# A change to a kernel

A Trainium2 kernel in raw Bass. Each change is traced through the code before it is run; then its result is given, and at the end why.

## The inputs

From the reference program:

~~~python
kernel_name = 'mk_macaron_d1_jaxref_r4_59a0f5'
~~~

The reference program's inputs, by name, type and shape:

~~~text
L0_attn_x: float32 [8, 1024, 256]
L0_attn_W: float32 [256, 256]
L0_attn_k_norm_w: float32 [16]
L0_attn_o_norm_w: float32 [256]
L0_attn_o_norm_b: float32 [256]
L0_attn_eta_raw: float32 [16]
L0_attn_lam_logit: float32 [16]
L0_ffn_wf: float32 [256, 256]
L0_ffn_uf: float32 [256, 256]
L0_ffn_bf: float32 [256]
L0_ffn_wi: float32 [256, 256]
L0_ffn_ui: float32 [256, 256]
L0_ffn_bi: float32 [256]
L0_ffn_wc: float32 [256, 256]
L0_ffn_uc: float32 [256, 256]
L0_ffn_bc: float32 [256]
L0_ffn_wo: float32 [256, 256]
L0_ffn_uo: float32 [256, 256]
L0_ffn_bo: float32 [256]
L0_ffn_in_c: float32 [256]
~~~

## The kernel

This version passes the check below. Parts that the changes do not touch are left out, as marked.

~~~python
from contextlib import ExitStack
import concourse.bass as bass
from concourse import mybir
F32 = mybir.dt.float32
I32 = mybir.dt.int32
ALU = mybir.AluOpType
ACT = mybir.ActivationFunctionType
AX = mybir.AxisListType
P = 128
B, L, D, H = 8, 1024, 256, 16
HD = D // H
KT = D // P
NB = L // P
C = 16
Q = 4
SETS = 4
LS = P // SETS
CHUNKS = L // 32
LN_EPS = 1e-5
RMS_EPS = 1.1920928955078125e-07
MAGIC = float(0x5F3759DF)
WF, WI, WC, WO, WS, UF, UI, UC, UO = range(9)
class Link:
    def __init__(self, eng, sem, base):
        self.eng, self.sem, self.at = eng, sem, base
    def __call__(self, ins):
        ins.then_inc(self.sem, 1)
        self.at = self.at + 1
        return self.at
    def wait(self):
        self.eng.wait_ge(self.sem, self.at)
    def wait_pos(self):
        wait_pos(self.eng, self.sem, self.at)
RSQRT_OPS = 11
LN_OPS = RSQRT_OPS + 1
def rsqrt(eng, link, y, x, a, src, eps, scale, ops):
    for k in ops:
        if k == 0:
            ins = eng.tensor_scalar(x, src, scale, eps, ALU.mult, ALU.add)
        elif k == 1:
            ins = eng.tensor_scalar(y.bitcast(I32), x.bitcast(I32), -0.5, MAGIC, ALU.mult, ALU.add)
        elif k % 3 == 2:
            ins = eng.tensor_tensor(a, y, y, ALU.mult)
        elif k % 3 == 0:
            ins = eng.scalar_tensor_tensor(out=a, in0=a, scalar=-0.5, in1=x, op0=ALU.mult, op1=ALU.mult)
        else:
            ins = eng.scalar_tensor_tensor(out=y, in0=a, scalar=1.5, in1=y, op0=ALU.add, op1=ALU.mult)
        link(ins)
        if k < ops[-1]:
            link.wait()
class LayerNorm:
    def __init__(self, stats, name, sem):
        self.x, self.a, self.rs, self.nm = (stats[:, k, :] for k in range(4))
        self.found, self.applied = sem(f"{name}_found"), sem(f"{name}_applied")
        self.bn_done = sem(f"{name}_bn_done")
    def stats_bn(self, dve, n, src, stats):
        link = Link(dve, self.bn_done, 16 * n)
        for b in range(8):
            link(dve.bn_stats(stats[:, b, 0:6], src[:, b, :]))
    def coefficients_bn(self, dve, n, stats):
        link = Link(dve, self.bn_done, 16 * n + 8)
        link.wait()
        for b in range(8):
            link(dve.bn_aggr(stats[:, b, 6:8], stats[:, b, 0:6]))
        link.wait()
        wait_pos(dve, self.applied, 8 * n)
        link = Link(dve, self.found, n * LN_OPS)
        rsqrt(dve, link, self.rs, self.x, self.a, stats[:, :, 7], LN_EPS, 1.0, range(RSQRT_OPS))
        link.wait()
        link(dve.scalar_tensor_tensor(out=self.nm, in0=stats[:, :, 6], scalar=-1.0, in1=self.rs,
                                      op0=ALU.mult, op1=ALU.mult))
    def apply(self, act, n, dst, src, tiles):
        act.wait_ge(self.found, (n + 1) * LN_OPS)
        for b in tiles:
            act.activation(dst[:, b, :], src[:, b, :], ACT.Identity, bias=self.nm[:, b:b + 1],
                           scale=self.rs[:, b:b + 1]).then_inc(self.applied, 1)
class Block:
    def __init__(self, n):
        self.n, self.p = n, n % 2
        self.real = 0 <= n < NB
        self.reuses = n >= 2
        self.landed = 16 * (n // 2 + 1)
        self.quarters_landed = 4 * self.landed
    def ahead(self, d):
        return Block(self.n + d)
def wait_pos(eng, sem, value):
    if value > 0:
        eng.wait_ge(sem, value)
class Bank:
    def __init__(self, k, ps, sem):
        self.ps, self.full, self.read = ps, sem(f"bank{k}_full"), sem(f"bank{k}_read")
PERIOD = {0: ([(2, "g3")], [(1, "ln2")]),
          1: ([(3, "ta4"), (2, "gt0")], [(2, "gt1"), (3, "ta5"), (2, "inv1"), (1, "apply")]),
          2: ([(1, "lt0"), (3, "ta6")], [(1, "lt1"), (2, "al"), (1, "square"), (2, "inv2")]),
          3: ([(3, "ta7"), (1, "v01")], [(1, "v23"), (2, "inv3"), (1, "sums")]),
          4: ([(2, "tt0")], [(2, "tt1"), (1, "rms"), (1, "key")]),
          5: ([(2, "ta0")], [(1, "keys"), (2, "ta1"), (-1, "ln1")]),
          6: ([(1, "kt0"), (2, "ta2")], [(1, "kt1"), (1, "km0"), (-1, "lc1")]),
          7: ([(1, "g0"), (-1, "ap0")], [(1, "g1"), (1, "km1"), (-1, "ap1")])}
LAST_GRAM, LAST_UNIT = [(1, "g2")], [(2, "ta3")]
GRAMS = ("g0", "g1", "g2", "g3")
UNITS = tuple(f"ta{m}" for m in range(8))
HOPS = 2 * CHUNKS
TILE = 8
SOLO = 6
JOIN = TILE * SOLO
FIRST_HOP = JOIN + 1
SECOND = TILE * NB
AT_POST = TILE
END = SECOND + TILE * NB + 3
def hop_at(i):
    s = i - FIRST_HOP
    return s if 0 <= s < HOPS else None
def pair_of(name):
    return (0, 1) if name.endswith("0") else (2, 3)
def fill_table():
    table, counts, turn, behind_hop, ahead_of_hop = {}, [0] * 8, {}, {}, {}
    last_hop = None
    def put(bank, *key):
        table[key] = (bank, counts[bank])
        counts[bank] += 1
        if bank >= 4:
            behind_hop[key] = last_hop
    def singles(banks, *keys):
        for key in keys:
            k = turn.get(banks, 0)
            put(banks[k % len(banks)], *key)
            turn[banks] = k + 1
    def pairs(banks, *keys):
        for key in keys:
            for par in range(2):
                put(banks[par], *key, par)
    def four(name, n, js=range(4)):
        return [(name, n, j) for j in js]
    def piece(name, n):
        if not 0 <= n < NB:
            return
        if name[:2] in ("gt", "tt", "lt", "kt"):
            singles((4, 5), *four(name[:2], n, pair_of(name)))
        elif name == "al":
            singles((4, 5), ("al", n))
        elif name in ("v01", "v23"):
            singles((4, 5), *four("v", n, (0, 1) if name == "v01" else (2, 3)))
        elif name in GRAMS:
            pairs((6, 7), ("g", n, int(name[1])))
        elif name in UNITS:
            m = int(name[2])
            put(6 + m % 2, "ta", n, m)
    singles((4, 5), *four("fr1", 0))
    for b in range(SOLO):
        for t in range(TILE):
            if t == 0 and b > 0:
                singles((4, 5), *four("fr1", b, (2, 3)))
            for behind, name in PERIOD[t][0]:
                piece(name, b - behind)
            if (b, t) == (0, 4):
                singles((4, 5), ("tab", 0))
            for behind, name in PERIOD[t][1]:
                piece(name, b - behind)
        for behind, name in LAST_GRAM:
            piece(name, b - behind)
        singles((4, 5), *four("fr1", b + 1, (0, 1)))
        for behind, name in LAST_UNIT:
            piece(name, b - behind)
        singles((4, 5), ("ct1", b))
    for i in range(JOIN, END):
        b, t = divmod(i, TILE)
        n = b - NB
        if t == 0 and n < NB:
            singles((4, 5) if i == JOIN else (2,), *four(*(("fr1", b) if n < 0 else ("fr2", n)), (2, 3)))
        if hop_at(i) is not None:
            last_hop = hop_at(i)
            ahead_of_hop[last_hop] = list(counts)
        for behind, name in PERIOD[t][0] + PERIOD[t][1] + (LAST_GRAM if t == TILE - 1 else []):
            piece(name, b - behind)
        if t == TILE - 1:
            if n + 1 < NB:
                singles((4, 5), *four(*(("fr1", b + 1) if n + 1 < 0 else ("fr2", n + 1)), (0, 1)))
            for behind, name in LAST_UNIT:
                piece(name, b - behind)
            if n < NB:
                singles((2,), ("ct1", b) if n < 0 else ("ct2", n))
    return table, behind_hop, ahead_of_hop
def build(nc, x, weights, cols, rows, lanes, out):
    ctx = ExitStack()
    with ctx:
        def sb(name, shape):
            return ctx.enter_context(nc.sbuf_tensor(name, shape, F32))[:]
        def sem(name):
            return ctx.enter_context(nc.semaphore(name))
        x1_d = nc.dram_tensor("x1_scratch", (NB, P, B, D), F32).ap()
        xs_d = nc.dram_tensor("xs_scratch", (CHUNKS, P, LS * 32), F32).ap()
        kg_d = nc.dram_tensor("kg_scratch", (NB, P, 2 * P * HD), F32).ap()
        e_d = nc.dram_tensor("e_scratch", (2, P, P * HD), F32).ap()
        alpha_d = nc.dram_tensor("alpha_scratch", (NB, P, P), F32).ap()
# ... lines 196 to 217 left out
        alpha_l = sb("alpha_l", [P, P])
        rms = sb("rms", [P, P])
        BD = B * D
        io = sb("ffn_rows", [P, 4 * BD])
        def rows_of(k):
            return io[:, k * BD:(k + 1) * BD].rearrange("p (b d) -> p b d", b=B)
        def cols_of(v):
            return v.rearrange("p (k b c) -> p k b c", k=KT, b=B)
        xn, xt = rows_of(0), [rows_of(2), rows_of(3)]
        xn_flat = io[:, 0:BD]
        gates = [sb(f"gates{q}", [P, 3, D]) for q in range(2)]
# ... lines 229 to 241 left out
        key_rows = sb("key_rows", [P, BD])
# ... lines 243 to 250 left out
        psum = ctx.enter_context(nc.psum_tensor("ps", [P, 8 * 512], F32))[:]
        ps = [psum[:, 512 * k:512 * k + 512] for k in range(8)]
        bank = [Bank(k, ps[k], sem) for k in range(8)]
        FILL, BEHIND_HOP, AHEAD_OF_HOP = fill_table()
        z_done = sem("p2_z_done")
        def refill(pe, *key):
            k, o = FILL[key]
            wait_pos(pe, bank[k].read, o)
            if BEHIND_HOP.get(key) is not None:
                pe.wait_ge(z_done, SETS * min(BEHIND_HOP[key] + 1, HOPS - 1))
            return bank[k]
        def filled(eng, *key):
            k, o = FILL[key]
            eng.wait_ge(bank[k].full, o + 1)
            return bank[k]
        def emptied(eng, *key):
            k, o = FILL[key]
            eng.wait_ge(bank[k].read, o + 1)
        def by_turns(name):
            return [sem(f"{name}{p}") for p in range(2)]
        x_in = by_turns("p1_x_in")
        GATES = [(w, u, j * D + m * P, m) for w, u, j in ((WF, UF, 0), (WI, UI, 1)) for m in range(KT)]
        CAND = [(WC, UC, m * P, m) for m in range(KT)]
        XMM = [(0, w, col, m, k) for w, _, col, m in GATES for k in range(KT)] + \
              [(1, w, col, m, k) for w, _, col, m in CAND for k in range(KT)]
        CMM = [(0, u, col, m, k) for _, u, col, m in GATES for k in range(KT)] + \
              [(1, u, col, m, k) for _, u, col, m in CAND for k in range(KT)]
        NX, FI = len(XMM), len(GATES) * KT
        class Ffn:
            def __init__(self, tag, fr, ct, hs, solo, stats, xnT):
                self.fr, self.ct, self.hs = fr, ct, hs
                self.solo, self.xnT = solo, xnT
                self.ln = LayerNorm(stats, f"{tag}_ln", sem)
                self.fi_full, self.fi_read = sem(f"{tag}_fi_full"), sem(f"{tag}_fi_read")
                self.g_full, self.g_read = sem(f"{tag}_g_full"), sem(f"{tag}_g_read")
                self.products, self.c_done = sem(f"{tag}_fc_ig"), sem(f"{tag}_c_done")
                self.h_full = sem(f"{tag}_h_full")
                self.h_read, self.h_act, self.x_done = sem(f"{tag}_h_read"), sem(f"{tag}_h_act"), sem(f"{tag}_x_done")
            def fi_b(self, b):
                return [ps[0], ps[1]] if b.n < self.solo else [ps[0]]
            def g_b(self, b):
                return [ps[2], ps[3]] if b.n < self.solo else [ps[1]]
            def h_b(self, b):
                return [ps[0], ps[2], ps[1], ps[3]] if b.n < self.solo else [ps[0], ps[1], ps[0], ps[1]]
            def freed(self, b, t):
                return (3, 5)[t] if b.n < self.solo else 5
            def pe_front(self, pe, b, fills):
                for j in fills:
                    r, k = j // 2, j % 2
                    pe.wait_ge(self.ln.applied, 8 * b.n + 4 * r + 4)
                    dst = refill(pe, self.fr, b.n, j)
                    for e in range(4):
                        mm = pe.transpose(dst.ps[:, e * P:(e + 1) * P], xn[:, 4 * r + e, k * P:(k + 1) * P], ident)
                    mm.then_inc(dst.full, 1)
            def act_front(self, act, b, fills):
                for j in fills:
                    r, k = j // 2, j % 2
                    if j in (0, 2):
                        wait_pos(act, self.h_full, 4 * (b.n - len(self.xnT)) + 2 + j)
                    src = filled(act, self.fr, b.n, j)
                    act.copy(self.xnT[b.n % len(self.xnT)][:, k, 4 * r:4 * r + 4, :],
                             src.ps.rearrange("p (r c) -> p r c", r=4)).then_inc(src.read, 1)
            def act_apply(self, act, b, tiles):
                if b.n > 0:
                    filled(act, self.fr, b.n - 1, 3)
                self.ln.apply(act, b.n, xn, xt[b.p], tiles)
            def pe_step(self, pe, b, t, lo=0, hi=2 * NX):
                fi_b, g_b = self.fi_b(b), self.g_b(b)
# ... lines 319 to 321 left out
                for x in range(lo, hi):
# ... lines 323 to 325 left out
                    if x == 0:
# ... lines 327 to 329 left out
                        if t < turns:
                            wait_pos(pe, self.h_read, 5 * (b.n - 1) + self.freed(b, t))
                        else:
                            pe.wait_ge(self.fi_read, 8 * b.n + t - turns + 1)
                    if x == FI and t > 0:
                        wait_pos(pe, self.g_read, 8 * b.n + t - turns + 1)
                    if x == NX:
                        pe.wait_ge(self.c_done, 8 * b.n + t)
                    rhs = self.xnT[b.n % len(self.xnT)][:, k, t, :] if x < NX else cst[:, k * P:(k + 1) * P]
                    mm = pe.matmul(banks[g][:, col:col + P], wt[:, w, k, m * P:(m + 1) * P], rhs,
                                   start=(x in (0, FI)), stop=(k == KT - 1 and (t == 0 or x >= NX)),
                                   skip_group_check=True)
                    last = x + (NX if t == 0 else 0)
                    if last in (NX + FI - 1, 2 * NX - 1):
                        mm.then_inc(full[g], 1)
            def act_step(self, act, b, t, parts=(0, 1)):
                q = t % 2
                fi_b, g_b = self.fi_b(b), self.g_b(b)
                fi, gb = fi_b[t % len(fi_b)], g_b[t % len(g_b)]
                bias = bias0 if t == 0 else colv
                if 0 in parts:
                    act.wait_ge(self.fi_full, 8 * b.n + t + 1)
# ... lines 352 to 364 left out
            def dve_step(self, dve, b, t, parts=(0, 1)):
                q = t % 2
                if 0 in parts:
                    dve.wait_ge(self.fi_read, 8 * b.n + t + 1)
                    if t == 0:
                        for m in range(KT):
                            a = dve.tensor_scalar(fc[:, m * P:(m + 1) * P], gates[q][:, 0, m * P:(m + 1) * P],
                                                  colv[:, 3, m:m + 1], None, ALU.mult)
                    else:
                        dve.wait_ge(self.c_done, 8 * b.n + t)
                        a = dve.tensor_tensor(fc, gates[q][:, 0, :], cst, ALU.mult)
# ... lines 376 to 381 left out
            def pe_cterm(self, pe, b):
                pe.wait_ge(self.c_done, 8 * b.n + 8)
                dst = refill(pe, self.ct, b.n)
                for k in range(KT):
                    mm = pe.matmul(dst.ps[:, 0:D], cst[:, k * P:(k + 1) * P], wt[:, UO, k, :],
                                   start=(k == 0), stop=(k == KT - 1))
                mm.then_inc(dst.full, 1)
            def pe_h(self, pe, b, j):
                if j == 0:
                    pe.wait_ge(self.fi_read, 8 * b.n + 8)
                h_b = self.h_b(b)
                if h_b[j] is self.g_b(b)[-1]:
                    pe.wait_ge(self.g_read, 8 * b.n + 8)
                if j >= 2 and h_b[j] is h_b[j - 2]:
                    pe.wait_ge(self.h_read, 5 * b.n + j)
                for e in range(2):
                    for k in range(KT):
                        mm = pe.matmul(h_b[j][:, e * D:(e + 1) * D], self.xnT[b.n % len(self.xnT)][:, k, 2 * j + e, :], wt[:, WO, k, :],
                                       start=(e == 0 and k == 0), stop=(k == KT - 1), skip_group_check=True)
                mm.then_inc(self.h_full, 1)
            def dve_cterm(self, dve, b):
                src = filled(dve, self.ct, b.n)
                wait_pos(dve, self.h_read, 5 * b.n)
                dve.tensor_tensor(cterm, src.ps[:, 0:D], rowv[:, 0, :], ALU.add).then_inc(src.read, 1)
            def dve_h(self, dve, b, j):
                dve.wait_ge(self.h_full, 4 * b.n + j + 1)
                emptied(dve, self.ct, b.n)
                wait_pos(dve, self.x_done, 4 * b.n + j + 1 - len(self.hs))
                dve.tensor_tensor(self.hs[j % len(self.hs)], self.h_b(b)[j].rearrange("p (e d) -> p e d", e=2),
                                  cterm.unsqueeze(1).to_broadcast([P, 2, D]), ALU.add).then_inc(self.h_read, 2 if j == 0 else 1)
            def act_h(self, act, b, j):
                act.wait_ge(self.h_read, 5 * b.n + j + 2)
                h = self.hs[j % len(self.hs)]
                act.activation(h, h, ACT.Tanh).then_inc(self.h_act, 1)
            def dve_x(self, dve, b, j):
                dve.wait_ge(self.h_act, 4 * b.n + j + 1)
                v = xt[b.p][:, 2 * j:2 * j + 2, :]
                dve.scalar_tensor_tensor(out=v, in0=self.hs[j % len(self.hs)], scalar=0.5, in1=v,
                                         op0=ALU.mult, op1=ALU.add).then_inc(self.x_done, 1)
        ff = Ffn("f1", "fr1", "ct1", hs, SOLO, stats_buf[0], [cols_of(io[:, BD:2 * BD])])
        x_out = by_turns("p1_x_out")
        kg_out, xs_stored, alpha_out = sem("p1_kg_out"), sem("p1_xs_stored"), sem("p1_alpha_out")
        ln2 = LayerNorm(stats_buf[1], "p1_ln2", sem)
        sq_done, ms_done, key_done, kg_done, halves, g_half, solved = (
            sem(f"p1_{k}") for k in ("sq_done", "ms_done", "key_done", "kg_done", "halves", "g_half", "solved"))
        KEY_OPS, KG_OPS = 2, 4
        MS_OPS = 1 + RSQRT_OPS
        SOLVE = 2 + 2 * (C - 2)
        xn2 = key_rows.rearrange("p (b d) -> p b d", b=B)
        xn2T = key_cols.rearrange("p (k b c) -> p k b c", k=KT, b=B)
        keyT = key_cols.rearrange("p (g t) -> p g t", t=P)
        keyTm = key_half.rearrange("p (e g t) -> p e g t", e=2, t=P)
        invT = inv_cols.rearrange("p (l w) -> p l w", w=2 * C)
        gram = key_rows.rearrange("p (l i) -> p l i", i=C)
        xs_rows = xs_out.rearrange("p (r t k) -> p r k t", r=2, t=32)
        inv4 = inv.rearrange("p (n j i) -> p n j i", j=C, i=C)
        def by_head(v):
            return v.rearrange("p (g d) -> p g d", d=HD)
        def kv_of(n):
            return kv[n % 2].rearrange("p (l w) -> p l w", w=2 * HD)
        def gram_of(f, par):
            gh, pp = f // 2, f % 2
            v = gram.rearrange("p (g r e) i -> p g r e i", r=4, e=2)
            return v[:, 8 * gh:8 * gh + 8, 2 * pp + par, :, :]
        def fills_of(name):
            return (0, 1) if name.endswith("01") else (2, 3)
        def prep_dve(dve, n, name):
            b = Block(n)
            link = Link(dve, ms_done, n * MS_OPS)
            if name == "ln2":
                dve.wait_ge(ff.x_done, 4 * (n + 1))
                ln2.stats_bn(dve, n, xt[b.p], bn_buf[0])
                ln2.coefficients_bn(dve, n, bn_buf[0])
            elif name == "ln1":
                dve.wait_ge(x_in[b.p], b.quarters_landed)
                ff.ln.stats_bn(dve, n, xt[b.p], bn_buf[3])
            elif name == "lc1":
                ff.ln.coefficients_bn(dve, n, bn_buf[3])
            elif name == "sums":
                dve.wait_ge(sq_done, n + 1)
                wait_pos(dve, key_done, KEY_OPS * n)
                link(dve.tensor_reduce(rms, by_head(key_half), AX.X, ALU.add))
            elif name == "rms":
                dve.wait_ge(ff.x_done, 4 * (n + 1))
                link = Link(dve, ms_done, n * MS_OPS + 1)
                link.wait()
                rsqrt(dve, link, rms, rms_x, rms_a, rms, RMS_EPS, 1.0 / HD, range(RSQRT_OPS))
            elif name == "key":
                dve.wait_ge(ms_done, (n + 1) * MS_OPS)
                filled(dve, "lt", n, 3)
                dve.wait_ge(sq_done, n + 1)
                dve.tensor_tensor(by_head(key_rows), by_head(key_rows), rms.unsqueeze(2).to_broadcast([P, P, HD]), ALU.mult).then_inc(key_done, 1)
            elif name == "keys":
                dve.wait_ge(key_done, KEY_OPS * n + 1)
                if n >= 2:
                    filled(dve, "ta", n - 2, 6)
                    filled(dve, "ta", n - 2, 7)
                dve.tensor_tensor(kv_of(n).rearrange("p (b h) w -> p b h w", h=H)[:, :, :, 0:HD], key_rows.rearrange("p (b h d) -> p b h d", h=H, d=HD),
                                  lam_tok.unsqueeze(1).unsqueeze(3).to_broadcast([P, B, H, HD]), ALU.mult).then_inc(key_done, 1)
            elif name in ("km0", "km1"):
                gh = int(name[2])
                emptied(dve, "kt", n, 2)
                emptied(dve, "kt", n, 3)
                if gh == 0:
                    dve.wait_ge(ms_done, n * MS_OPS + 1)
                else:
                    filled(dve, "g", n, 1, 0)
                    filled(dve, "g", n, 1, 1)
                for e in range(2):
                    dve.tensor_scalar(keyTm[:, e, :, :], keyT[:, 8 * gh:8 * gh + 8, :], w_mask[:, e:e + 1], None, ALU.mult).then_inc(halves, 1)
            elif name in GRAMS:
                f = int(name[1])
                for par in range(2):
                    dve.wait_ge(g_half, 8 * n + 2 * f + par + 1)
                    src = filled(dve, "g", n, f, par)
                    dve.scalar_tensor_tensor(out=gram_of(f, par),
                                             in0=src.ps.rearrange("p (g e i) -> p g e i", e=2, i=2 * C)[:, :, :, C:2 * C],
                                             scalar=mask[:, 1:2], in1=gram_of(f, par),
                                             op0=ALU.mult, op1=ALU.add).then_inc(src.read, 1)
        def prep_pool(pool, n, name):
            if name == "keys":
                wait_pos(pool, kg_out, 64 * n)
                pool.wait_ge(key_done, KEY_OPS * n + 1)
                for r in range(KG_OPS):
                    pool.tensor_tensor(kg_rows.rearrange("p (b h w) -> p b h w", h=H, w=2 * HD)[:, 2 * r:2 * r + 2, :, 0:HD],
                                       key_rows.rearrange("p (b h d) -> p b h d", h=H, d=HD)[:, 2 * r:2 * r + 2, :, :],
                                       g_tok.unsqueeze(1).unsqueeze(3).to_broadcast([P, 2, H, HD]), ALU.mult).then_inc(kg_done, 1)
        def prep_pe(pe, n, name):
            if name in ("lt0", "lt1"):
                if name == "lt0":
                    pe.wait_ge(ln2.applied, 8 * n + 4)
                else:
                    pe.wait_ge(ln2.applied, 8 * n + 8)
                for j in pair_of(name):
                    r, k = j // 2, j % 2
                    dst = refill(pe, "lt", n, j)
                    for e in range(4):
                        mm = pe.transpose(dst.ps[:, e * P:(e + 1) * P], xn2[:, 4 * r + e, k * P:(k + 1) * P], ident)
                    mm.then_inc(dst.full, 1)
            elif name in ("v01", "v23"):
                for j in fills_of(name):
                    if j == 0:
                        emptied(pe, "lt", n, 2)
                        emptied(pe, "lt", n, 3)
                    dst = refill(pe, "v", n, j)
                    for e in range(2):
                        for k in range(KT):
                            mm = pe.matmul(dst.ps[:, e * D:(e + 1) * D], xn2T[:, k, 2 * j + e, :], wt[:, WS, k, :],
                                           start=(e == 0 and k == 0), stop=(k == KT - 1), skip_group_check=True)
                    mm.then_inc(dst.full, 1)
            elif name in ("kt0", "kt1"):
                if name == "kt0":
                    pe.wait_ge(key_done, KEY_OPS * n + 1)
                for j in pair_of(name):
                    dst = refill(pe, "kt", n, j)
                    for e in range(4):
                        mm = pe.transpose(dst.ps[:, e * P:(e + 1) * P], key_rows[:, (4 * j + e) * P:(4 * j + e + 1) * P], ident)
                    mm.then_inc(dst.full, 1)
            elif name in GRAMS:
                gram_pe(pe, n, int(name[1]))
        def gram_pe(pe, n, f):
            gh, pp = f // 2, f % 2
            pe.wait_ge(halves, 4 * n + 2 * gh + 2)
            dst = [refill(pe, "g", n, f, par) for par in range(2)]
            mm = [None, None]
            for g in range(8):
                for q in range(Q):
                    for par in range(2):
                        row = slice(32 * (2 * pp + par), 32 * (2 * pp + par) + 32)
                        tok = slice(32 * q, 32 * q + 32)
                        mm[par] = pe.matmul(dst[par].ps[tok, 64 * g:64 * g + 64].rearrange("p (e i) -> p e i", e=2),
                                            keyT[row, 8 * gh + g, tok], keyTm[row, :, g, tok],
                                            start=True, stop=True, skip_group_check=True)
            for par in range(2):
                mm[par].then_inc(dst[par].full, 1)
        def prep_act(act, n, name):
            b = Block(n)
            if name == "apply":
                if n > 0:
                    filled(act, "gt", n - 1, 3)
                ln2.apply(act, n, xn2, xt[b.p], range(8))
            elif name in ("ap0", "ap1"):
                ff.act_apply(act, b, range(4 * int(name[2]), 4 * int(name[2]) + 4))
            elif name in ("lt0", "lt1"):
                for j in pair_of(name):
                    r, k = j // 2, j % 2
                    src = filled(act, "lt", n, j)
                    act.copy(xn2T[:, k, 4 * r:4 * r + 4, :], src.ps.rearrange("p (r c) -> p r c", r=4)).then_inc(src.read, 1)
            elif name == "square":
                act.activation(key_half, key_rows, ACT.Square).then_inc(sq_done, 1)
            elif name in ("v01", "v23"):
                for j in fills_of(name):
                    src = filled(act, "v", n, j)
                    if j == 0 and n >= 2:
                        filled(act, "ta", n - 2, 6)
                        filled(act, "ta", n - 2, 7)
                    act.copy(kv_of(n)[:, 32 * j:32 * j + 32, HD:2 * HD], by_head(src.ps)).then_inc(src.read, 1)
            elif name in ("kt0", "kt1"):
                for j in pair_of(name):
                    src = filled(act, "kt", n, j)
                    act.copy(keyT[:, 4 * j:4 * j + 4, :], src.ps.rearrange("p (g t) -> p g t", t=P)).then_inc(src.read, 1)
            elif name in GRAMS:
                f = int(name[1])
                if f == 0:
                    act.wait_ge(key_done, KEY_OPS * (n + 1))
                    act.wait_ge(kg_done, KG_OPS * (n + 1))
                for par in range(2):
                    src = filled(act, "g", n, f, par)
                    act.activation(gram_of(f, par), src.ps.rearrange("p (g e i) -> p g e i", e=2, i=2 * C)[:, :, :, 0:C],
                                   ACT.Copy, scale=mask[:, 0:1]).then_inc(g_half, 1)
        INV = {"inv1": range(C - 2, 10, -1), "inv2": range(10, 4, -1), "inv3": range(4, 0, -1)}
        def diagonal(v):
            return v.rearrange("p n j i -> p n (j i)")[:, :, 0:C * C:C + 1]
        def invT_of(a, j):
            return invT.rearrange("p l w -> p w l")[:, C * a + 4 * j:C * a + 4 * j + 4, :]
        def xs_of(m):
            kh, par = m // 2 % 2, m % 2
            return xs_rows[:, par, 16 * kh:16 * kh + 16, :]
        def solve_dve(dve, n, name):
            base = n * SOLVE
            if name in ("gt0", "gt1"):
                for j in pair_of(name):
                    src = filled(dve, "gt", n, j)
                    dve.tensor_tensor(inv.rearrange("p (n j i) -> p i n j", j=C, i=C)[:, 4 * j:4 * j + 4, :, :],
                                      src.ps.rearrange("p (i n j) -> p i n j", i=4, j=C),
                                      mt.rearrange("p j i -> p i j")[:, 4 * j:4 * j + 4, :].unsqueeze(2).to_broadcast([P, 4, 8, C]),
                                      ALU.mult).then_inc(src.read, 1)
            if name == "gt1":
                link = Link(dve, solved, base)
                emptied(dve, "gt", n, 2)
                emptied(dve, "gt", n, 3)
                link(dve.tensor_scalar(alpha_l.rearrange("p (n i) -> p n i", i=C), diagonal(inv4), sc[:, 3:4], 1.0, ALU.mult, ALU.add))
                link.wait()
                link(dve.memset(diagonal(inv4), 1.0))
            for m in INV.get(name, ()):
                link = Link(dve, solved, base + 2 + 2 * (C - 2 - m))
                w = C - 1 - m
                v = prod[:, 0:8 * m * w].rearrange("p (n j i) -> p n j i", n=8, i=w)
                link.wait()
                link(dve.tensor_tensor(v, inv4[:, :, 0:m, m:m + 1].to_broadcast([P, 8, m, w]),
                                       inv4[:, :, m:m + 1, m + 1:C].to_broadcast([P, 8, m, w]), ALU.mult))
                link.wait()
                link(dve.tensor_tensor(inv4[:, :, 0:m, m + 1:C], inv4[:, :, 0:m, m + 1:C], v, ALU.add))
            if name in ("tt0", "tt1"):
                if n > 0:
                    filled(dve, "ta", n - 1, 6)
                    filled(dve, "ta", n - 1, 7)
                for j in pair_of(name)[1:]:
                    src = filled(dve, "tt", n, j)
                    for a in range(2):
                        ins = dve.tensor_scalar(invT_of(a, j), src.ps.rearrange("p (i l) -> p i l", i=4), mask[:, a:a + 1], None, ALU.mult)
                    ins.then_inc(src.read, 1)
            if name in UNITS and int(name[2]) % 2 == 1:
                m = int(name[2])
                src = filled(dve, "ta", n, m)
                wait_pos(dve, xs_stored, 32 * (2 * n + m // 4))
                dve.tensor_scalar(xs_of(m), src.ps.rearrange("p (k t) -> p k t", t=32), w_x, None, ALU.mult).then_inc(src.read, 1)
        def solve_act(act, n, name):
            if name == "al":
                src = filled(act, "al", n)
                wait_pos(act, alpha_out, 16 * n)
                act.copy(alpha[:, 2, :], src.ps[:, 0:P]).then_inc(src.read, 1)
            if name in ("tt0", "tt1"):
                if n > 0:
                    filled(act, "ta", n - 1, 6)
# ... lines 647 to 657 left out
        def solve_pe(pe, n, name):
            if name in ("gt0", "gt1"):
                emptied(pe, "g", n, 3, 0)
                emptied(pe, "g", n, 3, 1)
                v = gram.rearrange("p l i -> p i l")
                for j in pair_of(name):
# ... lines 664 to 666 left out
                    mm.then_inc(dst.full, 1)
            if name == "al":
                pe.wait_ge(solved, n * SOLVE + 1)
                dst = refill(pe, "al", n)
                pe.transpose(dst.ps[:, 0:P], alpha_l, ident).then_inc(dst.full, 1)
            if name in ("tt0", "tt1"):
                pe.wait_ge(solved, (n + 1) * SOLVE)
                v = inv.rearrange("p (t i) -> p i t", i=C)
# ... lines 675 to 697 left out
        def blocks(count):
            return [Block(i) for i in range(count)]
        def pieces(eng, b, names, prep, solve):
            for behind, name in names:
                if 0 <= b.n - behind < NB:
                    prep(eng, b.n - behind, name)
                    solve(eng, b.n - behind, name)
        def nothing(eng, n, name):
            return None
        def store_x1(sp, b, quarters):
            for j in quarters:
                sp.wait_ge(ff.x_done, 4 * b.n + j + 1)
                sp.dma_start(x1_d[b.n][:, 2 * j:2 * j + 2, :], xt[b.p][:, 2 * j:2 * j + 2, :]).then_inc(x_out[b.p], 16)
        def load_x(sp, b, quarters):
            for j in quarters:
                sp.wait_ge(ln2.applied, 8 * (b.n - 2) + 2 * j + 2)
                sp.wait_ge(x_out[b.p], b.ahead(-2).quarters_landed)
                sp.dma_start(xt[b.p][:, 2 * j:2 * j + 2, :], x_v[b.n][:, 2 * j:2 * j + 2, :]).then_inc(x_in[b.p], 16)
        def store_kg(sp, b, quarters):
            for j in quarters:
                part = slice(j * 2 * BD // 4, (j + 1) * 2 * BD // 4)
                sp.wait_ge(kg_done, KG_OPS * b.n + j + 1)
                sp.dma_start(kg_d[b.n][:, part], kg_rows[:, part]).then_inc(kg_out, 16)
        def store_alpha(sp, b):
            emptied(sp, "al", b.n)
            sp.dma_start(alpha_d[b.n], alpha[:, 2, :]).then_inc(alpha_out, 16)
        def store_xs(sp, b, qp):
            for m in range(4 * qp, 4 * qp + 4):
                emptied(sp, "ta", b.n, m)
            for r in range(2):
                sp.dma_start(xs_d[Q * b.n + 2 * qp + r], xs_out[:, r * C * LS * 2:(r + 1) * C * LS * 2]).then_inc(xs_stored, 16)
        def transfers(sp, b, t):
            prep, solve, stored = b.ahead(-1), b.ahead(-2), b.ahead(-3)
            if t in (0, 4) and stored.real:
                store_xs(sp, stored, t // 4)
            if t in (0, 1) and prep.real:
                store_x1(sp, prep, (2 * t, 2 * t + 1))
            if t in (2, 3) and prep.real and prep.ahead(2).real:
                load_x(sp, prep.ahead(2), (2 * t - 4, 2 * t - 3))
            if t == 3 and solve.real:
                store_alpha(sp, solve)
            if t in (6, 7) and prep.real:
                store_kg(sp, prep, (2 * t - 12, 2 * t - 11))
        def first_sp(sp):
            for b in blocks(SOLO):
                for t in range(TILE):
                    wait_pos(sp, ff.c_done, 8 * b.n + t)
                    transfers(sp, b, t)
        def first_dve(dve):
            for b in blocks(SOLO):
                for t in range(8):
                    pieces(dve, b, PERIOD[t][0], prep_dve, solve_dve)
                    ff.dve_step(dve, b, t)
                    if b.n == 0:
                        tables_dve(dve, t)
                    if t == 0 and b.ahead(-1).real:
                        for j in (2, 3):
                            ff.dve_x(dve, b.ahead(-1), j)
                    pieces(dve, b, PERIOD[t][1], prep_dve, solve_dve)
                pieces(dve, b, LAST_GRAM + LAST_UNIT, prep_dve, solve_dve)
                ff.dve_cterm(dve, b)
# ... lines 759 to 764 left out
        def first_pool(pool):
            for b in blocks(SOLO):
                for t in range(8):
                    pieces(pool, b, PERIOD[t][1], prep_pool, nothing)
        def first_pe(pe):
            for b in blocks(SOLO):
                for t in range(8):
                    ff.pe_step(pe, b, t, 0, NX)
                    if t == 0 and b.n > 0:
                        ff.pe_front(pe, b, (2, 3))
                    pieces(pe, b, PERIOD[t][0], prep_pe, solve_pe)
                    ff.pe_step(pe, b, t, NX, 2 * NX)
                    if (b.n, t) == (0, 4):
                        tables_pe(pe)
                    pieces(pe, b, PERIOD[t][1], prep_pe, solve_pe)
                ff.pe_h(pe, b, 0)
                pieces(pe, b, LAST_GRAM, prep_pe, solve_pe)
# ... lines 782 to 787 left out
        def first_act(act):
            for b in blocks(SOLO):
                for t in range(8):
                    if t == 0 and b.n > 0:
                        ff.act_front(act, b, (2, 3))
                    pieces(act, b, PERIOD[t][0], prep_act, solve_act)
                    ff.act_step(act, b, t)
                    if t == 0 and b.n > 0:
                        for j in (2, 3):
                            ff.act_h(act, b.ahead(-1), j)
                    pieces(act, b, PERIOD[t][1], prep_act, solve_act)
                pieces(act, b, LAST_GRAM, prep_act, solve_act)
                ff.act_front(act, b.ahead(1), (0, 1))
# ... lines 801 to 807 left out
        E_BANK = ps[3]
        S_BANKS = psum[:, 4 * 512:8 * 512].rearrange("p (k w) -> p k w", w=SETS * HD)
        POST_OPS = 3 * B
# ... lines 811 to 817 left out
        def load_xs(sp, s):
            j, a = divmod(s, 2)
            wait_pos(sp, ks_full, s - 1)
            sp.wait_ge(xs_stored, 32 * (j // 2 + 1))
            sp.dma_start(xsb[:, 2 * C * LS * a:2 * C * LS * a + C * LS], xs_d[j][:, C * LS * a:C * LS * (a + 1)]).then_inc(xs_in[a], 16)
        def load_kg(sp, s):
            j, a = divmod(s, 2)
            n, q = j // Q, j % Q
            wait_pos(sp, kte_full, s - 1)
            sp.wait_ge(kg_out, 64 * (n + 1))
            tok = 32 * q + C * a
            for g in range(Q):
                sp.dma_start(kgb[32 * g + C * a:32 * g + C * a + C, a, :],
                             kg_d[n][tok:tok + C, 8 * P * g:8 * P * (g + 1)]).then_inc(kg_in[a], 16)
# ... lines 832 to 858 left out
        def hop_act(act, s):
            j, a = divmod(s, 2)
            act.wait_ge(ks_full, s + 1)
            wait_pos(act, aligned[a], 16 * Q * j)
            act.copy(es[a], E_BANK).then_inc(e_done, 1)
        def state_of(v, c):
            return v[32 * c:32 * c + HD, :, HD * c:HD * c + HD]
        def by_act(s):
            return range(2, SETS)
        def state_act(act, s):
            if s == HOPS - 1:
                return
            act.wait_ge(kte_full, s + 1)
            for c in by_act(s):
                act.copy(state_of(zbd, c), state_of(S_BANKS, c)).then_inc(z_done, 1)
        def state_dve(dve, s):
            if s == HOPS - 1 or len(by_act(s)) == SETS:
                return
            dve.wait_ge(kte_full, s + 1)
            for c in range(SETS):
                if c not in by_act(s):
                    dve.tensor_copy(state_of(zbd, c), state_of(S_BANKS, c)).then_inc(z_done, 1)
        def hop_sp(sp, s):
            j, a = divmod(s, 2)
            n, q = j // Q, j % Q
            if q == 0 and a == 0:
                wait_pos(sp, y_in, 16 * (n - 1))
            sp.wait_ge(e_done, s + 1)
            for g in range(Q):
                tok = slice(32 * q + C * a, 32 * q + C * a + C)
                sp.dma_start(e_d[n % 2, tok, 4 * P * g:4 * P * (g + 1)],
                             es[a][32 * g + C * a:32 * g + C * a + C, :]).then_inc(aligned[a], 16)
        def post_of(i):
            n, u = divmod(i - FIRST_HOP - AT_POST, TILE)
            return (Block(n), u) if 0 <= n < NB else (None, None)
        def post_dve(dve, i):
            b, u = post_of(i)
# ... lines 896 to 898 left out
            if u == 1:
# ... lines 900 to 906 left out
                ln3.stats_bn(dve, n, xn, bn_buf[1])
            elif u == 2:
                ln3.coefficients_bn(dve, n, bn_buf[1])
            elif u == 5:
                dve.wait_ge(post_done, POST_OPS * (n + 1))
                fg.ln.stats_bn(dve, n, xt[b.p], bn_buf[2])
                fg.ln.coefficients_bn(dve, n, bn_buf[2])
        def post_act(act, i, half):
            b, u = post_of(i)
            if b is None:
                return
            tiles = range(4 * half, 4 * half + 4)
            if u == 3:
                ln3.apply(act, b.n, xn, xn, tiles)
            elif u == 6:
                fg.ln.apply(act, b.n, xn, xt[b.p], tiles)
        def post_pool(pool, i):
            b, u = post_of(i)
# ... lines 925 to 927 left out
            if u == 2:
                pool.wait_ge(x1_in[p], b.landed)
                for r in range(8):
                    pool.tensor_tensor(xt[p][:, r, :], xt[p][:, r, :], rowv[:, 2, :], ALU.add).then_inc(post_done, 1)
            if u == 3:
                for r in range(8):
                    pool.wait_ge(ln3.applied, 8 * n + r + 1)
                    pool.tensor_tensor(xn[:, r, :], xn[:, r, :], rowv[:, 1, :], ALU.mult).then_inc(post_done, 1)
                    pool.wait_ge(post_done, POST_OPS * n + 8 + 2 * r + 1)
                    pool.tensor_tensor(xt[p][:, r, :], xt[p][:, r, :], xn[:, r, :], ALU.add).then_inc(post_done, 1)
        def step_of(i):
            b, t = divmod(i, TILE)
            if b < NB:
                return ff, Block(b), t
            return (fg, Block(b - NB), t) if b < 2 * NB else (None, None, t)
        def ending(i):
            b, t = divmod(i, TILE)
            if t != 0 or i == JOIN or b > 2 * NB:
                return None, None
            return (ff, Block(b - 1)) if b <= NB else (fg, Block(b - 1 - NB))
        def starting(i):
            f, b, t = step_of(i + 1)
            return (f, b) if f is not None and t == 0 else (None, None)
        def period_of(i, part):
            b, t = divmod(i, TILE)
            return Block(b), PERIOD[t][part]
        def second_pe(pe):
            for i in range(JOIN, END):
# ... lines 956 to 968 left out
                if f is not None:
                    f.pe_step(pe, b, t, *((0, NX) if t == 0 else (NX, NX + FI)))
                if t == 0 and f is not None:
                    f.pe_front(pe, b, (3,))
# ... lines 973 to 991 left out
        def second_act(act):
            for i in range(JOIN, END):
# ... lines 994 to 1015 left out
                if done is not None:
                    for j in (2, 3) if old is ff else range(4):
                        old.act_h(act, done, j)
                for part in range(2):
# ... lines 1020 to 1034 left out
        def second_dve(dve):
            for i in range(JOIN, END):
# ... lines 1037 to 1055 left out
                if done is not None:
                    for j in (2, 3) if old is ff else range(4):
                        old.dve_x(dve, done, j)
                post_dve(dve, i)
# ... lines 1060 to 1066 left out
        def second_pool(pool):
            for i in range(JOIN, END):
                post_pool(pool, i)
                pieces(pool, *period_of(i, 1), prep_pool, nothing)
        def second_sp(sp):
# ... lines 1072 to 1074 left out
            for i in range(JOIN, END):
# ... lines 1076 to 1078 left out
                if u == 0:
# ... lines 1080 to 1082 left out
                    if n == 0:
                        filled(sp, "fr1", NB - 1, 3)
                    else:
                        filled(sp, "fr2", n - 1, 3)
                    sp.dma_start(xn_flat, e_d[n % 2]).then_inc(y_in, 16)
# ... lines 1088 to 1097 left out
                if t == 1 and prep.real and not prep.ahead(2).real:
                    sp.wait_ge(ln2.applied, 8 * (prep.n + 1))
                    sp.wait_ge(x_out[prep.p], prep.quarters_landed)
                    sp.dma_start(xt[prep.p], x1_d[prep.n + 2 - NB]).then_inc(x1_in[prep.p], 16)
                n = b - 1 - NB
                if t == 1 and n >= 0:
                    sp.wait_ge(fg.x_done, 4 * (n + 1))
                    sp.dma_start(out_v[n], xt[n % 2]).then_inc(o_out[n % 2], 16)
                if t == 2 and n >= 0 and n + 2 < NB:
                    sp.wait_ge(o_out[n % 2], Block(n).landed)
                    sp.dma_start(xt[n % 2], x1_d[n + 2]).then_inc(x1_in[n % 2], 16)
            for p in range(2):
                sp.wait_ge(o_out[p], 16 * (NB // 2))
# ... lines 1111 to 1113 left out
        def tables_dve(dve, t):
            if t == 0:
# ... lines 1116 to 1131 left out
                link(dve.memset(mt, 0.0))
            elif t == 1:
                link = Link(dve, cs, TAB_OPS)
                link.wait()
# ... lines 1136 to 1164 left out
                for a in range(2):
                    link(dve.tensor_copy(kgb[:, a, :].rearrange("p (l w) -> p l w", w=2 * HD)[:, :, 0:HD],
                                         unit[1 - a].unsqueeze(1).to_broadcast([P, LS, HD])))
            elif t == 4:
                link = Link(dve, cs, TAB_OPS + C + 18)
                src = filled(dve, "tab", 0)
# ... lines 1171 to 1183 left out
        TAB_OPS = 1 + 4 + 2 * (C - 1) + 4
        sc8 = sb("sc8", [P, 8])
        def tables_pe(pe):
            dst = refill(pe, "tab", 0)
            pe.wait_ge(cs, TAB_OPS)
            for k in range(3):
                mm = pe.transpose(dst.ps[:, k * P:(k + 1) * P], spread3[k], ident)
            mm.then_inc(dst.full, 1)
        with nc.Block() as block:
            @block.sync
            def _(sp):
                for p in range(2):
                    for j in range(4):
                        sp.dma_start(xt[p][:, 2 * j:2 * j + 2, :], x_v[p][:, 2 * j:2 * j + 2, :]).then_inc(x_in[p], 16)
                sp.dma_start(colv[:], cols).then_inc(v_in, 16)
                sp.dma_start(lanev[:], lanes).then_inc(v_in, 16)
                sp.dma_start(rowv[:], rows.rearrange("(o r) d -> o r d", o=1).to_broadcast([P, 4, D])).then_inc(v_in, 16)
                for w in range(9):
                    sp.dma_start(wt[:, w], weights[w].rearrange("(k p) m -> p k m", p=P)).then_inc(w_in, 16)
            @block.gpsimd
            def _(pool):
                nc.gpsimd.memset(ident[:], 0.0).then_inc(id_z, 1)
                pool.wait_ge(id_z, 1)
                nc.gpsimd.affine_select(out=ident[:], in_=ident[:], compare_op=ALU.not_equal, fill=1.0, base=0,
                                        pattern=[[-1, P]], channel_multiplier=1).then_inc(id_d, 1)
            @block.scalar
            def _(act):
                act.wait_ge(v_in, 48)
                nc.scalar.activation(sc[:, 0:1], lanev[:, 0:1], ACT.Sigmoid).then_inc(ca, 1)
                nc.scalar.activation(sc[:, 1:2], lanev[:, 1:2], ACT.Tanh).then_inc(ca, 1)
                ff.act_apply(act, Block(0), range(8))
                ff.act_front(act, Block(0), range(4))
            @block.tensor
            def _(pe):
                pe.wait_ge(w_in, 16 * 9)
                pe.wait_ge(v_in, 48)
                for g, u in enumerate((UF, UI, UC)):
                    for m in range(KT):
                        for k in range(KT):
                            mm = pe.matmul(ps[0][:, g * KT + m:g * KT + m + 1], wt[:, u, k, m * P:(m + 1) * P],
                                           colv[:, 3, k:k + 1], start=(k == 0), stop=(k == KT - 1))
                mm.then_inc(cu, 1)
                pe.wait_ge(id_d, 1)
                ff.pe_front(pe, Block(0), range(4))
            @block.vector
            def _(dve):
                dve.wait_ge(ca, 2)
                prep_dve(dve, 0, "ln1")
                prep_dve(dve, 0, "lc1")
                dve.wait_ge(cu, 1)
                dve.tensor_tensor(bias0[:], ps[0][:, 0:3 * KT].rearrange("p (g m) -> p g m", m=KT),
                                  colv[:, 0:3, :], ALU.add).then_inc(cs, 1)
        with nc.Block() as block:
            @block.sync
            def _(sp):
                first_sp(sp)
                second_sp(sp)
            @block.vector
            def _(dve):
                first_dve(dve)
                second_dve(dve)
            @block.gpsimd
            def _(pool):
                first_pool(pool)
                second_pool(pool)
            @block.scalar
            def _(act):
                first_act(act)
                second_act(act)
            @block.tensor
            def _(pe):
                first_pe(pe)
                second_pe(pe)
def kernel(**a):
# ... lines 1258 to 1263 left out
    arrays = {
# ... lines 1265 to 1268 left out
        "rows": np.ascontiguousarray(np.stack([g[f + "bo"], g["L0_attn_o_norm_w"], g["L0_attn_o_norm_b"],
                                               np.tile(g["L0_attn_k_norm_w"], H)])),
        "lanes": np.ascontiguousarray(np.stack([np.tile(g["L0_attn_lam_logit"], B),
                                                np.tile(g["L0_attn_eta_raw"], B)]).T),
    }
    nc = bacc.Bacc("TRN2", target_bir_lowering=False, num_devices=1)
    args = [nc.dram_tensor(k, v.shape, mybir.dt.from_np(v.dtype), kind="ExternalInput").ap()
            for k, v in arrays.items()]
    out = nc.dram_tensor("out_0", (B, L, D), F32, kind="ExternalOutput").ap()
# ... lines 1278 to 1281 left out
~~~

## The check

Each version is built for the chip and then run in the instruction-level simulator with its race detector on. The run must end, and the outputs must be finite and agree with the reference within bounds. A version can fail by a data race, a semaphore race, a deadlock, NaN or inf, wrong values, a read of memory that it has not written, or a refusal by the build. The simulator fills memory that was never written with NaN and refuses most reads of bytes that still belong to an earlier tile.

## Change 1, to the kernel above

~~~diff
--- before.py
+++ after.py
@@ -89,14 +89,14 @@
 class Bank:
     def __init__(self, k, ps, sem):
         self.ps, self.full, self.read = ps, sem(f"bank{k}_full"), sem(f"bank{k}_read")
-PERIOD = {0: ([(2, "g3")], [(1, "ln2")]),
-          1: ([(3, "ta4"), (2, "gt0")], [(2, "gt1"), (3, "ta5"), (2, "inv1"), (1, "apply")]),
-          2: ([(1, "lt0"), (3, "ta6")], [(1, "lt1"), (2, "al"), (1, "square"), (2, "inv2")]),
-          3: ([(3, "ta7"), (1, "v01")], [(1, "v23"), (2, "inv3"), (1, "sums")]),
-          4: ([(2, "tt0")], [(2, "tt1"), (1, "rms"), (1, "key")]),
-          5: ([(2, "ta0")], [(1, "keys"), (2, "ta1"), (-1, "ln1")]),
-          6: ([(1, "kt0"), (2, "ta2")], [(1, "kt1"), (1, "km0"), (-1, "lc1")]),
-          7: ([(1, "g0"), (-1, "ap0")], [(1, "g1"), (1, "km1"), (-1, "ap1")])}
+PERIOD = {0: ([(2, "g3")], [(2, "gt0"), (1, "ln2")]),
+          1: ([(3, "ta4")], [(2, "gt1"), (1, "lc2"), (3, "ta5"), (1, "apa")]),
+          2: ([(2, "inv1"), (3, "ta6"), (1, "apb")], [(1, "lt0"), (2, "al"), (1, "square"), (2, "inv2")]),
+          3: ([(1, "lt1"), (3, "ta7")], [(1, "v01"), (1, "sums"), (2, "inv3")]),
+          4: ([(1, "v23")], [(2, "tt0"), (1, "rms"), (1, "key")]),
+          5: ([(2, "tt1"), (-1, "ln1")], [(1, "keys"), (2, "ta0")]),
+          6: ([(1, "kt0"), (2, "ta1"), (-1, "lc1")], [(1, "kt1"), (2, "ta2"), (1, "km0"), (-1, "ap0")]),
+          7: ([(1, "g0"), (-1, "ap1")], [(1, "g1"), (1, "km1")])}
 LAST_GRAM, LAST_UNIT = [(1, "g2")], [(2, "ta3")]
 GRAMS = ("g0", "g1", "g2", "g3")
 UNITS = tuple(f"ta{m}" for m in range(8))
@@ -451,6 +451,7 @@
             if name == "ln2":
                 dve.wait_ge(ff.x_done, 4 * (n + 1))
                 ln2.stats_bn(dve, n, xt[b.p], bn_buf[0])
+            elif name == "lc2":
                 ln2.coefficients_bn(dve, n, bn_buf[0])
             elif name == "ln1":
                 dve.wait_ge(x_in[b.p], b.quarters_landed)
@@ -556,10 +557,10 @@
                 mm[par].then_inc(dst[par].full, 1)
         def prep_act(act, n, name):
             b = Block(n)
-            if name == "apply":
+            if name in ("apa", "apb"):
                 if n > 0:
                     filled(act, "gt", n - 1, 3)
-                ln2.apply(act, n, xn2, xt[b.p], range(8))
+                ln2.apply(act, n, xn2, xt[b.p], range(4) if name == "apa" else range(4, 8))
             elif name in ("ap0", "ap1"):
                 ff.act_apply(act, b, range(4 * int(name[2]), 4 * int(name[2]) + 4))
             elif name in ("lt0", "lt1"):
@@ -568,6 +569,7 @@
                     src = filled(act, "lt", n, j)
                     act.copy(xn2T[:, k, 4 * r:4 * r + 4, :], src.ps.rearrange("p (r c) -> p r c", r=4)).then_inc(src.read, 1)
             elif name == "square":
+                act.wait_ge(ln2.applied, 8 * (n + 1))
                 act.activation(key_half, key_rows, ACT.Square).then_inc(sq_done, 1)
             elif name in ("v01", "v23"):
                 for j in fills_of(name):
~~~

### Trace

**Step 1. Hunks.**
- `PERIOD`: `gt0` moves to t=0 second half. `ln2` splits, with `lc2` at t=1. `apply` becomes `apa` (t=1) and `apb` (t=2 first half). `inv1`, `lt*`, `v*`, `tt*`, `ta0`-`ta2`, `ln1`, `lc1` and `ap*` shift by half-steps. This touches banks 4-7 through `fill_table`, and `key_rows`, `key_cols`, `inv`, `xn`.
- `prep_dve`: `ln2` keeps `stats_bn`; `lc2` does `coefficients_bn` on `bn_buf[0]`.
- `prep_act`: `apa` applies tiles 0-3, `apb` tiles 4-7, on `ln2.applied`.
- `square` gains `act.wait_ge(ln2.applied, 8 * (n + 1))`.

**Step 2. Names and table.** Could a new name be mistaken for another? `piece` tests `name[:2] in ("gt", "tt", "lt", "kt")` and `name == "al"`; `"apa"`, `"apb"` and `"lc2"` match nothing and add no fill. The solvers guard `int(name[2])` by `name in UNITS`. The table walks first half then second half, as `first_pe` does, so counts follow the new PE order. Each bank's `read` count rises one fill at a time, because `refill` waits for `read >= o`. Consistent.

**Step 3. The split LayerNorm.** For n=0: `stats_bn` raises `bn_done` 0 to 8; `coefficients_bn` starts its link at `16 * n + 8` = 8, waits 8, adds 8 aggregates, waits 16. For n=5 the figures are 80, 88, 96. Only `ln2` and `lc2` use this semaphore. `wait_pos(dve, self.applied, 8 * n)` protects `rs` and `nm` from the previous apply. With `ln2` at b's t=0 and `lc2` at t=1, no other piece writes `bn_buf[0]`. Nothing breaks here.

**Step 4. `apa`/`apb` over `key_rows`.** `xn2`, `gram` and the keys share the buffer. Might tiles 0-3 overwrite a gram that PE still reads? Both names wait `filled(act, "gt", n - 1, 3)`; PE matmuls complete in program order, so all gram reads of block n-1 are finished. That fill itself waits `emptied(pe, "g", n, 3, ...)`, so DVE's update is finished; Pool's read of the keys was waited for through `kg_done` at `g0`. At b=2, n=1: `gt1` of block 0 precedes `apa` on PE's t=1, and DVE empties `gt0` at t=0 and `gt1` at t=1, so no wait circles. `lt0` needs `8 * n + 4` and transposes r=0, tiles 0-3; `lt1` needs `8 * n + 8`. Both counts match the split.

**Step 5. `square`.** It formerly followed `lt1` on ACT, whose fill implied all tiles applied. Now `lt1` is at t=3. Is the read of `key_rows` ordered with ACT's own writes? The new wait for all eight completions closes it. Its output `key_half` aliases `keyTm`; the last gram read precedes `gt`, waited for by `apa`. DVE's `key`, which overwrites `key_rows`, still waits `sq_done` and `filled(dve, "lt", n, 3)`.

**Step 6. `lt`, `v`, `kt` on `key_cols`.** PE runs `lt1` at t=3 first half, and `v01` in the second half waits `emptied` on `lt` 2 and 3, which ACT copies in its first half. ACT's `v01` waits `ta` n-2 units 6 and 7: at b=5, n=4, that is block 2, and PE has issued `ta6` at t=2 and `ta7` at t=3 before `v01`. `v23` at t=4 precedes `kt0` at t=6, so a filled `kt` implies the `v` reads are complete. Ordered.

**Step 7. Inverse chain.** `gt0` at t=0 on PE needs `g3` emptied; DVE does that at t=0 first half, after ACT's part. Does DVE's `gt0` overwrite `inv` under the previous `tt`? DVE waited `filled` on `tt` 3 one block earlier, which is PE's last read of `inv`. `inv1` at t=2 starts at `base + 2`, after the `memset` in `gt1`; its link continues 2, 4 and so on through `inv2` and `inv3` in unchanged order, reaching 30 = `SOLVE`. `tt0` at t=4 second half comes after. `tt` still waits `ta` n-1 units 6, 7, issued by t=3. `ta0` now follows `tt1` by half a step. The bodies of `ta` on PE and of `tt` on ACT are left out, and are not guessed at.

**Step 8. `xs_out` and x loads.** `ta1` of block n needs `xs_stored >= 64 * n`, supplied by the t=4 store of block n-1 in the same period; `ta1` is at t=6. `ln1` at t=5 waits `quarters_landed`; `load_x` for b+1 at t=2, 3 needs `ln2.applied` of block b-1, complete at t=2, and nothing on ACT before `apb` needs that load. `lc1` (t=6 first), `ap0` (t=6 second) and `ap1` (t=7 first) keep their order, and `found` gates each apply. `act_apply` waits `fr` of the previous block, so `xn` is free.

**Step 9. SP blocking in the second phase.** At t=1, `sp.wait_ge(ln2.applied, 8 * (prep.n + 1))` now depends on `apb`, one iteration later on ACT. This is the sharpest deadlock question. It occurs with prep.n=6 at i=57 and prep.n=7 at i=65. At i=58, hop 9 has `aligned[1]` >= 64*4, met by hop 7's transfers at i=56. Its input loads need `ks_full >= s - 1` (`load_xs`) and `kte_full >= s - 1` (`load_kg`), both 8, so the two-buffer scheme permits them after hop 7. The printed lines after the blocking wait hold only x1 loads and output stores, none needed before `apb`. DVE's `lc2` at i=57 needs no later transfer; `y_in` is issued above the wait. Pool's x1 use comes at u=2, i=59, after `apb`. Where `second_sp` places `load_xs` and `load_kg` is left out; the printed guards let them run ahead, and no printed line makes a cycle.

**Step 10. Bank 4-7 against the hops.** A hop at iteration i covers fills of earlier iterations through `ahead_of_hop`. Does any moved name separate a fill from its reader? Every piece name drives writer and readers in the same half of the same period, so no reader moves behind the next hop. The interior of `second_pe`, `second_act` and `second_dve` is left out. Bank 6/7 order (`ta0`, `ta1`, `ta2`, `g0`, `g1`, `g2`, `ta3`, `g3`, `ta4`) is regenerated by the same table.

**Step 11. Grams and statistics.** `km0` (t=6) waits `emptied` on `kt` 2, 3 and `ms_done` past `sums`; `km1` waits `g1` filled; `g2` waits `halves` of `4 * n + 4`. `sums` at t=3 follows `square` at t=2, and `rms` and `key` at t=4 follow in link order. No count changes.

**Step 12. Weighing.** No fault was met in the printed lines. The riskiest new access is ACT's `square` reading `key_rows` before `lt1`; its added wait on `ln2.applied` closes it. The remaining doubt is the SP wait at i=57 and 65 and the unprinted loop bodies. The forecast is a pass.

Verdict before the run: it passes the check (chance of passing: 84 in 100).

### Result

The version passed the check. It also gave the right result on a Trainium2 chip.

## Why change 1 passed

A near version failed with a data race:

~~~text
RaceCondition: Single-core race (core 0)
READ(key_rows) without proper synchronization with prior op WRITE(key_rows) which is Activation instruction #95, but this READ is only synchronized with Activation instructions through #94.
Prior Instruction I-6311 : ACT Activation wait:S[p1_ln2_found]>=12 out=[dt.float32@key_rows_set+1024:[[2048, 128], [1, 256]]] in=[dt.float32@ffn_rows_set+5120:[[8192, 128], [1, 256]], dt.float32@ln_stats1_set+28:[[32, 128], [1, 1]], dt.float32@ln_stats1_set+20:[[32, 128], [1, 1]], 0] func=ActivationFunctionType.Identity  update:S[p1_ln2_applied]++1
[cut]
~~~

From that version to this one:

~~~diff
--- before.py
+++ after.py
@@ -570,4 +570,5 @@
                     act.copy(xn2T[:, k, 4 * r:4 * r + 4, :], src.ps.rearrange("p (r c) -> p r c", r=4)).then_inc(src.read, 1)
             elif name == "square":
+                act.wait_ge(ln2.applied, 8 * (n + 1))
                 act.activation(key_half, key_rows, ACT.Square).then_inc(sq_done, 1)
             elif name in ("v01", "v23"):
~~~

`apb` now runs at t=2 first half, while `square` is at t=2 second half and `lt1` only at t=3. In the kernel before the change `lt1` stood before `square`: its ACT copies need PE fills, and PE waited `8 * n + 8`, so all eight applies had completed. After the move only `lt0` precedes `square`, and its PE wait is `8 * n + 4`, which covers tiles 0-3.

The near version shows the gap. Its writer waits `p1_ln2_found` at 12, so n=0. It writes `key_rows_set+1024` from `ffn_rows_set+5120` with statistics at `+28` and `+20`. These offsets are tile 4, the first write of `apb`. The reader is synchronized only through #94, likely tile 3, the last that `lt0` vouches for. The message cuts the reader off; it is likely `square`, the read that the differing line guards.

The line `act.wait_ge(ln2.applied, 8 * (n + 1))` waits for all eight increments. The rule is that on engines other than PE, order on one engine's queue does not by itself make an earlier write visible. It comes from the message (both instructions likely on ACT) and from the Bass rule that same-engine waits are often required. The Trainium skill measures such stale reads on VectorE, and one with a ScalarE accumulator output used as `scale`.

The trace in hindsight. The forecast was right. Step 5 decided it: it saw that `square` no longer follows `lt1` and that the new wait covers all eight applies. Step 4 supplies the matching count, `lt0` at `8 * n + 4`. The run settles for the simulator the doubt of step 9, SP blocking at i=57 and i=65, and the refill order of step 10. Steps 7, 9 and 10 rested partly on left-out lines: the `ta` and `tt` bodies, where `second_sp` places its loads, and the interiors of the second-phase loops. The chip run gave the right result as well.

To carry over. When a schedule change moves an ACT read ahead of the PE round trip that used to prove ACT's own earlier writes complete, count which tiles the remaining waits cover and look for a direct wait on the rest.
